# Two graph message-passing layers with tensor products over bucketed edges

A Trainium2 kernel in raw Bass, and a series of changes to it. Each change is traced through the code, then its result is given.

Edges are turned into records, and each message is scattered by Pool into a slot of the 125-node tile it belongs to; edges that get no slot go to trash rows and are handled by a separate spill loop. For each chunk of 16 edge columns, SP loads records and 25-node table windows, the tensor engine forms messages, and Pool scatters them into `slots[layer]`, whose ranks SP zero-fills strip by strip. Node steps then load a tile's slots, sum them with one-hot matmuls, form the tensor products and normalise, while layer 0's node steps already run layer 1's chunks. Sweeps are partly unrolled and partly run in hardware loops, with `within` treating loop-valued indices as inside every bound. All order between engines and DMAs comes from explicit semaphores with counted thresholds.

## The inputs

The reference program's inputs, by name, type and shape:

~~~text
x: float32 [12500, 160]
src: int32 [200000]
dst: int32 [200000]
edge_attr_4: float32 [200000, 4]
node_vec1: float32 [12500, 1]
L0_gnn_wm000: float32 [64, 1, 64]
L0_gnn_wm011: float32 [64, 1, 32]
L0_gnn_wm101: float32 [32, 1, 32]
L0_gnn_wm110: float32 [32, 1, 64]
L0_gnn_lm0: float32 [64, 64]
L0_gnn_lm1: float32 [32, 32]
L0_gnn_wu000: float32 [64, 64, 64]
L0_gnn_wu011: float32 [64, 32, 32]
L0_gnn_wu101: float32 [32, 64, 32]
L0_gnn_wu110: float32 [32, 32, 64]
L0_gnn_lu0: float32 [64, 64]
L0_gnn_lu1: float32 [32, 32]
L1_gnn_Wm_ss: float32 [64, 64]
L1_gnn_Wm_vv: float32 [32, 64]
L1_gnn_Wm_sv: float32 [64, 32]
L1_gnn_Wm_vs: float32 [32, 32]
L1_gnn_Lm_s: float32 [64, 64]
L1_gnn_Lm_v: float32 [32, 32]
L1_gnn_Wu_ss: float32 [64, 64, 64]
L1_gnn_Wu_vv: float32 [32, 32, 64]
L1_gnn_Wu_sv: float32 [64, 32, 32]
L1_gnn_Wu_vs: float32 [32, 64, 32]
L1_gnn_Lu_s: float32 [64, 64]
L1_gnn_Lu_v: float32 [32, 32]
~~~

## The kernel

This version passes the check below. Parts that the changes do not touch are left out, as marked.

~~~python
from contextlib import ExitStack
import concourse.bass as bass
import numpy as np
from concourse import mybir
ALU = mybir.AluOpType
ACT = mybir.ActivationFunctionType
AX_X = mybir.AxisListType.X
F32 = mybir.dt.float32
I32 = mybir.dt.int32
BF16 = mybir.dt.bfloat16
P = 128
S = 64
V = 32
D = S + 3 * V
HM = 125
BLOCKS = 17
CAP = BLOCKS * P
ROW = 168
LOCAL = D
EPS = 1e-5
REC = 8
REL, LOC, DIST, SRC, DST = 0, 1, 2, 6, 7
UB = 8
CB = 2 * UB
PAIRS = UB // 2
WIN = 25
CHANNELS = 5
WROWS = CHANNELS * WIN
SLACK = 24
COUNT_COLS = 4
STRIP = 22
AHEAD = 5
LAG = 7
LEAD = 8
MISS, PAD = 1e6, 2e6
SS = S * S
KV = 2 * V
MIX = V * KV
VV = V * V
QC = VV // P
ROUND = 1024
R0, R1 = SS // ROUND, MIX // ROUND
RS_ALL = R0 + R1
USES = R0 + 3 * R1
def used(r):
    return r + 1 if r < R0 else R0 + 3 * (r + 1 - R0)
# ... lines 47 to 57 left out
def build(nc, x, src, dst, attr, weights, out):
    N = x.shape[0]
    E = src.shape[0]
    NT = N // HM
    BLKS = -(-E // P)
    NCH = -(-BLKS // CB)
    UNITS = 2 * NCH
    NCOL = NCH * CB
    NPAIR = NCOL // 2
    PIECE = 512
    FULL = E // (PIECE * P)
    REST = E - FULL * PIECE * P
    REST_BLKS, REST_EDGES = REST // P, REST % P
    LASTB = NCOL - FULL * PIECE
    SLOTS = NT * CAP
    TRASH = N
    ZROWS = -(-(N + P) // P) * P
    ZERO = 11
    ZEROS = ZROWS // P // ZERO
    STRIPS = next(c + 1 for c in range(NCH) if STRIP * (c + AHEAD + 1) >= CAP)
    assert NT * HM == N and NT % 2 == 0 and NCH % 2 == 0 and ZEROS * ZERO * P == ZROWS
    assert 0 < LASTB <= P and LASTB % CB == 0 and PIECE % CB == 0 and (COUNT_COLS + 1) * NT <= 512
    def last_tile(c):
        return min(NT - 1, (2 * UB * (CB // 2 - 1) + P * c + SLACK + WIN - 1) // HM)
    assert all(last_tile(c) <= min(c + 3, NT - 1) for c in range(NCH)) and LAG == 7 and LEAD == 8
    slots = [nc.dram_tensor(f"slots{layer}", [SLOTS + 4 * UB * P, ROW], F32).ap() for layer in range(2)]
    table = [nc.dram_tensor(f"table{layer}", [N, CHANNELS * D], F32).ap() for layer in range(2)]
    spill_sums = [nc.dram_tensor(f"spill_sums{layer}", [ZROWS, D], F32).ap() for layer in range(2)]
    x_mid = nc.dram_tensor("x_mid", [N, D], F32).ap()
    recs_d = nc.dram_tensor("edge_recs", [NCH, P, CB * REC], F32).ap()
    with ExitStack() as whole:
        def sb(name, shape, dt=F32, ctx=whole):
            return ctx.enter_context(nc.sbuf_tensor(name, shape, dt))
        def sem(name):
            return whole.enter_context(nc.semaphore(name))
        def bank(name, n=1):
            return whole.enter_context(nc.psum_tensor(name, [P, 512 * n], F32))
# ... lines 95 to 145 left out
        so.attr = [sb(f"attr_n{b}", [P, 4, P * 4], F32, early) for b in range(2)]
        so.src_l = sb("src_last", [P, 1, P], I32, early)
        so.dst_l = sb("dst_last", [P, 1, P], I32, early)
        so.attr_l = sb("attr_last", [P, 1, P * 4], F32, early)
        so.src_f = sb("src_f", [P, 4, P], F32, early)
# ... lines 151 to 153 left out
        so.tmp = sb("sort_tmp", [P, 2, PIECE], F32, early)
        so.bucket_i = sb("bucket_i", [P, PIECE], I32, early)
        so.base = sb("base_f", [P, PIECE // 2], F32, early)
        so.edge = sb("edge_out", [P, PIECE // CB, CB, REC], F32, early)
        so.bound_i = sb("bound_i", [P, NPAIR], I32, early)
        so.bound = sb("bound", [P, NPAIR], F32, early)
        so.rank_bound_i = sb("rank_bound_i", [P, NCH], I32, early)
        so.rank_bound = sb("rank_bound", [P, NCH], F32, early)
        so.bucket = sb("bucket", [P, NCOL], F32, early)
        so.miss = sb("miss", [P, NCOL], F32, early)
        so.trash_slot_i = sb("trash_slot_i", [P, 4 * UB], I32, early)
        so.trash_slot = sb("trash_slot", [P, 4 * UB], F32, early)
        so.trash_i = sb("trash_i", [P, 1], I32, early)
        so.ones_row = sb("ones_row", [P, UB], F32, early)
        so.so_far = sb("so_far", [P, 2, UB], F32, early)
        so.iota_i = sb("bucket_iota_i", [P, NT], I32, early)
        so.iota = sb("bucket_iota", [P, NT], F32, early)
        so.node_iota_i = sb("node_iota_i", [P, HM], I32, early)
        so.after = sb("after_bf", [P, P], BF16, early)
        so.ones = sb("ones_bf", [P, P], BF16, early)
        so.onehot = sb("bucket_onehot", [P, 2, COUNT_COLS + 1, NT], BF16, early)
# ... lines 175 to 179 left out
        early.close()
        msgs = [sb(f"msgs{b}", [P, BLOCKS, ROW]) for b in range(2)]
        onehot = sb("onehot", [P, BLOCKS, HM])
        xt = [sb(f"xt{b}", [P, D]) for b in range(2)]
# ... lines 184 to 222 left out
        LS = [layer_sems(layer) for layer in range(2)]
        block = whole.enter_context(nc.Block())
        def chunk_sweep(eng, chunk):
            for c in range(2):
                chunk((c, c // 2, c % 2))
            with eng.Fori(1, 45) as i:
                chunk((2 * i, i, 0))
                chunk((2 * i + 1, i, 1))
            for c in range(90, NCH):
                chunk((c, c // 2, c % 2))
        def step_sweep(eng, step):
            def static(t):
                c = t - LAG
                step((t, t // 2, t % 2), (c, c // 2, c % 2))
            for t in range(2 + LAG):
                static(t)
            with eng.Fori(4, 48) as i:
                step((2 * i + 1, i, 1), (2 * i - 6, i - 3, 0))
                step((2 * i + 2, i + 1, 0), (2 * i - 5, i - 3, 1))
            for t in range(97, NCH + LAG):
                static(t)
        def node_sweep(eng, step):
            for t in range(5):
                step((t, t // 2, t % 2), (-1, -1, 1))
            with eng.Fori(2, 48) as i:
                step((2 * i + 1, i, 1), (-1, -1, 1))
                step((2 * i + 2, i + 1, 0), (-1, -1, 1))
            for t in range(97, NT + 2):
                step((t, t // 2, t % 2), (-1, -1, 1))
        def within(k, lo, hi):
            return not isinstance(k, int) or lo <= k < hi
        def later(k):
            c, ck, cb = k
            return (c + 1, ck, 1) if cb == 0 else (c + 1, ck + 1, 0)
        def earlier(k):
            c, ck, cb = k
            return (c - 1, ck - 1, 1) if cb == 0 else (c - 1, ck, 0)
        def tile_of(k):
            c, ck, cb = k
            return (c + LEAD, ck + LEAD // 2, cb)
        @block.sync
        def _(sp):
            def carry():
                sp.sem_inc(sp_go, 1)
            def load_piece(to_s, to_d, to_a, n, pc, loaded):
                e0 = pc * PIECE * P
                for to, frm, w in ((to_s, src, 1), (to_d, dst, 1), (to_a, attr, 4)):
                    sp.dma_start(to[:, :, :], frm[e0 * w:(e0 + PIECE * P) * w].rearrange("(g q e) -> q g e", q=P, e=P * w)
                                 ).then_inc(loaded, 16)
# ... lines 272 to 280 left out
            def load_table_x(k):
                m, mh, b = k
                if within(m, 2, NT):
                    sp.wait_ge(LS[0]["t_turned"], m - 1)
                sp.dma_start(tx[b][0:HM, :], x[bass.ds(m * HM, HM), :]).then_inc(tx_in[b], 16)
# ... lines 286 to 310 left out
            def fill_ranks(layer, r0, r1, filled):
                rows = slots[layer][0:SLOTS, :].rearrange("(t r) c -> t r c", r=CAP)
                sp.dma_start(rows[:, r0:r1, :] if isinstance(r0, int) else rows[:, bass.ds(r0, r1), :],
                             zero[0:NT, :].unsqueeze(1).broadcast_to([NT, r1 - r0 if isinstance(r0, int) else r1, ROW])).then_inc(filled, 16)
            def fill(layer, k):
                c, ck, cb = k
                filled = LS[layer]["filled"][cb]
                if within(c, 2, NCH):
                    sp.wait_ge(filled, 16 * ck)
                if isinstance(c, int):
                    fill_ranks(layer, STRIP * (c + AHEAD), min(CAP, STRIP * (c + AHEAD + 1)), filled)
                else:
                    fill_ranks(layer, STRIP * c + STRIP * AHEAD, STRIP, filled)
# ... lines 324 to 331 left out
            def put_piece(pc, chunks):
                c0 = pc * (PIECE // CB)
                sp.wait_ge(edge_made, pc + 1)
                sp.dma_start(recs_d[c0:c0 + chunks].rearrange("c p f -> p c f"),
                             so.edge[:, 0:chunks, :, :].rearrange("p c k f -> p c (k f)")).then_inc(edge_put, 16)
# ... lines 337 to 342 left out
            sp.wait_ge(edge_put, 16 * (FULL + 1))
            def load_recs(layer, k):
                c, ck, cb = k
                s = LS[layer]
                if within(c, 2, NCH):
                    sp.wait_ge(s["picked"], 4 * c - 4)
                    sp.wait_ge(s["located"], 2 * c - 2)
                sp.dma_start(rec[cb][:, :, :].rearrange("p k f -> p (k f)"), recs_d[bass.ds(c, 1)].rearrange("c p f -> (c p) f")
                             ).then_inc(s["rec_in"][cb], 16)
            def load_windows(layer, k):
                c, ck, cb = k
                s = LS[layer]
                at = [sp.value_load(base_i[0:1, bass.ds(8 * c + p, 1)], min_val=0, max_val=N - WIN) for p in range(2 * PAIRS)]
                if isinstance(c, int):
                    for m in (last_tile(c) - 1, last_tile(c)):
                        if m >= 0:
                            sp.wait_ge(s["t_stored"][m % 2], 16 * (m // 2) + 16)
                else:
                    sp.wait_ge(s["t_stored"][0], 16 * (ck + (1 if cb == 0 else 2)) + 16)
                    carry()
                    sp.wait_ge(s["t_stored"][1], 16 * (ck + 1) + 16)
                    carry()
                for hh in range(2):
                    q = 2 * cb + hh
                    if within(c, 2, NCH):
                        sp.wait_ge(s["msg"], 8 * c + 4 * hh - 12)
                    for p in range(PAIRS):
                        sp.dma_start(win[q][0:WROWS, p, :], table[layer][bass.ds(at[PAIRS * hh + p], WIN), :].rearrange("n (c f) -> c n f", c=CHANNELS)
                                     ).then_inc(s["win_in"][q], 16)
            def store_table(layer, k):
                m, mh, b = k
                s = LS[layer]
                sp.wait_ge(s["t_out"], m + 1)
                sp.dma_start(table[layer][bass.ds(m * HM, HM), :], tab[b][0:HM, :]).then_inc(s["t_stored"][b], 16)
            for m in range(LEAD - 1):
                store_table(0, (m, m // 2, m % 2))
                load_table_x((m + 2, (m + 2) // 2, m % 2))
            load_recs(0, (0, 0, 0))
            load_recs(0, (1, 0, 1))
            load_windows(0, (0, 0, 0))
            def chunk(k):
                c, ck, cb = k
                if within(c, 0, STRIPS - 2):
                    fill(0, (c + 2, ck + 1, cb))
                if within(c, 0, NCH - 2):
# ... lines 388 to 399 left out
            def node_step(layer, k, chunk):
                (t, half, b), (c, ck, cb) = k, chunk
                s = LS[layer]
                frm, to = (x, x_mid) if layer == 0 else (x_mid, out)
                if within(t, 0, NT):
                    if within(t, 2, NT):
                        sp.wait_ge(s["h_ready"], t - 1)
                        sp.wait_ge(s["q_mul"], t - 1)
                    sp.dma_start(xt[b][0:HM, :], frm[bass.ds(t * HM, HM), :]).then_inc(s["x_in"][b], 16)
                if layer == 0:
                    if within(t, 3, NT + 3):
                        store_table(1, (t - 3, half - 1 if b == 1 else half - 2, 1 - b))
                    if within(c, -2, STRIPS - 2):
                        fill(1, later(later(chunk)))
                    if within(c, -2, NCH - 2):
                        load_recs(1, later(later(chunk)))
                    if within(c, -1, NCH - 1):
                        load_windows(1, later(chunk))
                if within(t, 0, NT - 1):
                    if within(t, 1, NT):
                        sp.wait_ge(s["edges_done"], t)
                    load_spilled(layer, later(k))
                if within(t, 2, NT + 2):
                    sp.wait_ge(s["normed"], 2 * t - 2)
                    sp.dma_start(to[bass.ds((t - 2) * HM, HM), :], res[b][0:HM, :]).then_inc(s["stored"][b], 16)
                if within(t, 0, NT - 2):
                    sp.wait_ge(s["edges_done"], t + 1)
                    load_msgs(layer, (t + 2, half + 1, b))
            def load_msgs(layer, k):
                t, half, b = k
                sp.dma_start(msgs[b][:, :, :], slots[layer][bass.ds(t * CAP, CAP), :].rearrange("(p k) c -> p k c", k=BLOCKS)
                             ).then_inc(LS[layer]["msgs_in"][b], 16)
            def load_spilled(layer, k):
                t, half, b = k
                sp.dma_start(spill_in[b][0:HM, :], spill_sums[layer][bass.ds(t * HM, HM), :]).then_inc(LS[layer]["spill_in"][b], 16)
            for layer in range(2):
                s = LS[layer]
                if layer == 1:
# ... lines 438 to 445 left out
                if layer == 0:
                    step_sweep(sp, lambda k, chunk: node_step(0, k, chunk))
                else:
                    node_sweep(sp, lambda k, chunk: node_step(1, k, chunk))
            for b in range(2):
                sp.wait_ge(LS[1]["stored"][b], 16 * (NT // 2))
        @block.gpsimd
        def _(g):
            g.memset(so.src_l[:, :, :], N).then_inc(padded, 1)
            g.memset(so.dst_l[:, :, :], 0).then_inc(padded, 1)
            g.memset(so.attr_l[:, :, :], 0.0).then_inc(padded, 1)
            g.iota(so.iota_i[:, :], [[1, NT]], base=0, channel_multiplier=0).then_inc(iotas, 1)
            g.iota(so.trash_slot_i[:, :], [[P, 4 * UB]], base=SLOTS, channel_multiplier=1).then_inc(iotas, 1)
            g.iota(so.node_iota_i[:, :], [[1, HM]], base=0, channel_multiplier=0).then_inc(iotas, 1)
            g.iota(so.trash_i[:, :], [[0, 1]], base=TRASH, channel_multiplier=1).then_inc(iotas, 1)
            g.iota(so.bound_i[:, :], [[2 * UB, NPAIR]], base=SLACK, channel_multiplier=0).then_inc(iotas, 1)
            g.iota(so.rank_bound_i[:, :], [[STRIP, NCH]], base=STRIP * (AHEAD + 1), channel_multiplier=0).then_inc(iotas, 1)
            g.memset(ones_f[:, :], 1.0).then_inc(iotas, 1)
            g.memset(so.ones[:, :], 1.0).then_inc(iotas, 1)
            g.wait_ge(iotas, 8)
            g.affine_select(ident[:, :], ones_f[:, :], [[1, P]], ALU.is_equal, 0.0, base=0, channel_multiplier=-1).then_inc(iotas, 1)
            g.affine_select(so.after[:, :], so.ones[:, :], [[1, P]], ALU.is_gt, 0.0, base=0, channel_multiplier=-1).then_inc(iotas, 1)
            g.affine_select(after[:, :], ones_f[:, :], [[1, P]], ALU.is_gt, 0.0, base=0, channel_multiplier=-1).then_inc(iotas, 1)
            def carry():
                g.sem_inc(dma_go, 1)
            def scatter(layer, k, hh):
                c, ck, cb = k
                s, q = LS[layer], 2 * cb + hh
                g.wait_ge(s["located"], 2 * c + hh + 1)
                if within(c, 0, STRIPS):
                    g.wait_ge(s["filled"][cb], 16 * ck + 16)
                for p in range(PAIRS):
# ... lines 478 to 482 left out
            def chunk(k):
                scatter(0, k, 0)
                scatter(0, k, 1)
# ... lines 486 to 490 left out
            def spill(layer):
                s = LS[layer]
                if layer == 0:
                    g.wait_ge(placed, UNITS)
                    for b in range(2):
                        g.wait_ge(s["t_stored"][b], 16 * (NT // 2))
                else:
                    for b in range(2):
                        g.wait_ge(s["t_stored"][b], 16 * (NT // 2))
                    g.wait_ge(LS[0]["q_turned"], 2 * NT)
                g.iota(row_id.bitcast(I32), [[CB * P, NCH], [1, CB]], base=0, channel_multiplier=CB).then_inc(s["sp_ids"], 1)
                with g.If(n_spill > 0):
                    with g.Fori(0, n_spill) as k:
                        g.wait_ge(s["sp_index"], 4 * k + 1)
                        carry()
                        g.indirect_dma_start(out=spill_rec[:, :], out_offset=None, in_=recs_d.rearrange("c p (k f) -> (c p k) f", f=REC),
                                             in_offset=bass.IndirectOffsetOnAxis(ap=spill_idx[:, 0:1], axis=0)).then_inc(s["sp_rec"], 16)
                        g.wait_ge(s["sp_index"], 4 * k + 2)
                        carry()
                        g.indirect_dma_start(out=spill_tab[:, :], out_offset=None, in_=table[layer][:, :],
                                             in_offset=bass.IndirectOffsetOnAxis(ap=spill_idx[:, 1:2], axis=0)).then_inc(s["sp_tab"], 16)
                        g.wait_ge(s["sp_index"], 4 * k + 3)
                        carry()
                        g.indirect_dma_start(out=spill_rows[:, :], out_offset=None, in_=spill_sums[layer][:, :],
                                             in_offset=bass.IndirectOffsetOnAxis(ap=spill_idx[:, 2:3], axis=0)).then_inc(s["sp_old"], 16)
                        g.wait_ge(s["sp_index"], 4 * k + 4)
                        carry()
                        g.indirect_dma_start(out=spill_sums[layer][:, :], out_offset=bass.IndirectOffsetOnAxis(ap=spill_idx[:, 2:3], axis=0),
                                             in_=spill_rows[:, :], in_offset=None).then_inc(s["sp_put"], 16)
                        g.wait_ge(s["sp_put"], 16 * k + 16)
                        carry()
                g.nop().then_inc(s["sp_done"], 1)
            def node_step(layer, k, chunk):
                (t, half, b), (c, ck, cb) = k, chunk
                s = LS[layer]
                if within(t, 1, NT + 1):
                    n, nb, nh = t - 1, 1 - b, half if b == 1 else half - 1
                    g.wait_ge(s["x_in"][nb], 16 * nh + 16)
                    g.wait_ge(s["y_out"], 4 * n + 4)
                    if within(n, 1, NT):
                        g.wait_ge(s["q_turned"], 2 * n)
                    else:
                        g.wait_ge(s["sp_done"], 1)
                    g.tensor_tensor(q3[0:HM, :].rearrange("p (i u v) -> p i u v", i=3, u=V),
                                    xt[nb][0:HM, S:D].rearrange("p (u i) -> p i u", i=3).unsqueeze(3).broadcast_to([HM, 3, V, V]),
                                    yv[nb][0:HM, :, 0:V].unsqueeze(2).broadcast_to([HM, 3, V, V]), ALU.mult).then_inc(s["q_mul"], 1)
                if layer == 0 and within(c, 0, NCH):
                    if isinstance(c, int) and c == 0:
                        g.wait_ge(LS[1]["first_fill"], 16)
                    scatter(1, chunk, 0)
                    scatter(1, chunk, 1)
# ... lines 542 to 546 left out
        def _(ve):
# ... lines 548 to 553 left out
            for b in range(2):
                ve.memset(tab[b][:, :], 0.0)
            for q in range(4):
                ve.memset(pay[q][:, :, :], 0.0)
            ve.memset(eps_col[:, :], EPS)
            ve.memset(so.onehot[:, :, :, :], 0.0)
            ve.memset(so.before[:, :, :], 0.0)
            ve.memset(so.so_far[:, :, :], 0.0)
            ve.memset(so.ones_row[:, :], 1.0).then_inc(consts, 1)
            ve.wait_ge(iotas, 11)
            ve.tensor_copy(so.iota[:, :], so.iota_i[:, :])
            ve.tensor_copy(so.trash_slot[:, :], so.trash_slot_i[:, :])
            ve.tensor_copy(node_iota[:, :], so.node_iota_i[:, :])
            ve.tensor_copy(win_iota[:, :], so.node_iota_i[:, 0:WIN])
            ve.tensor_copy(trash[:, :], so.trash_i[:, :])
            ve.tensor_copy(so.bound[:, :], so.bound_i[:, :])
            ve.tensor_copy(so.rank_bound[:, :], so.rank_bound_i[:, :]).then_inc(consts, 1)
            ve.wait_ge(consts, 2)
            ve.tensor_scalar(so.bound[:, :], so.bound[:, :], float(N - WIN), None, ALU.min)
            ve.tensor_scalar(so.rank_bound[:, :], so.rank_bound[:, :], float(CAP), None, ALU.min).then_inc(consts, 1)
            n = 0
            def chain(ins):
                nonlocal n
                n += 1
                ins.then_inc(keyed, 1)
                ve.wait_ge(keyed, n)
            def keys(pc, cols, groups, src_i, dst_i, loaded, times):
# ... lines 581 to 593 left out
                chain(ve.tensor_tensor(base, dv.rearrange("p (k a) -> p k a", a=2)[0:1, :, 0], so.bound[0:1, c0 // 2:(c0 + cols) // 2], ALU.min))
                ve.tensor_copy(base_i[0:1, c0 // 2:(c0 + cols) // 2], base).then_inc(based, 1)
                chain(ve.tensor_scalar(tmp, sv, 0.5, 1.0 / HM, ALU.add, ALU.mult))
                chain(ve.tensor_scalar(bi, tmp, -0.5, None, ALU.add))
# ... lines 598 to 628 left out
            def select(layer, k, hh):
# ... lines 630 to 639 left out
                ve.tensor_tensor(z[:, :, 1:CHANNELS, :], z[:, :, 0:1, :].broadcast_to([P, UB, CHANNELS - 1, WIN]),
                                 e[:, :, DIST:DIST + 4].unsqueeze(3).broadcast_to([P, UB, CHANNELS - 1, WIN]), ALU.mult).then_inc(s["picked"], 1)
            LINKS = 16
            def bucket_rows(g, pb):
                ve.tensor_tensor(so.onehot[:, pb, 0:COUNT_COLS, :],
                                 so.bucket[:, bass.ds(g * COUNT_COLS, COUNT_COLS)].unsqueeze(2).broadcast_to([P, COUNT_COLS, NT]),
                                 so.iota[:, :].unsqueeze(1).broadcast_to([P, COUNT_COLS, NT]), ALU.is_equal).then_inc(hot, 1)
            def rank_unit(k, hh):
                c, ck, cb = k
                u = 2 * c + hh
                m = 0
                def link(ins):
                    nonlocal m
                    m += 1
                    ins.then_inc(ranking, 1)
                    ve.wait_ge(ranking, LINKS * u + m)
                for pb in range(2):
# ... lines 657 to 661 left out
                    pick = so.pick[:, pb, :, :]
                    link(ve.tensor_tensor(so.before[:, 1 - pb, :], so.before[:, pb, :], cnt[:, COUNT_COLS, :], ALU.add))
                    link(ve.tensor_tensor(pick, cnt[:, 0:COUNT_COLS, :],
                                          so.before[:, pb, :].unsqueeze(1).broadcast_to([P, COUNT_COLS, NT]), ALU.add))
                    link(ve.tensor_tensor(pick, pick, so.onehot[:, pb, 0:COUNT_COLS, :], ALU.mult))
                    link(ve.tensor_reduce(so.rank[:, hh, COUNT_COLS * pb:COUNT_COLS * (pb + 1)], pick, AX_X, ALU.add))
                cols = bass.ds(UB * u, UB)
                rank, so_far = so.rank[:, hh, :], so.so_far[:, hh, :]
                pl = [so.place[:, hh, j, :] for j in range(6)]
                link(ve.tensor_tensor(pl[0], rank, so.miss[:, cols], ALU.add))
                link(ve.tensor_tensor(pl[1], pl[0], so.rank_bound[:, bass.ds(c, 1)].broadcast_to([P, UB]), ALU.is_ge))
                link(ve.scalar_tensor_tensor(pl[2], pl[0], (MISS + PAD) / 2, pl[1], ALU.is_lt, ALU.mult))
                link(ve.tensor_tensor_scan(so_far, so.ones_row[:, :], pl[2], so.so_far[:, 1 - hh, UB - 1:UB], ALU.mult, ALU.add))
                ve.tensor_tensor(spill_at[:, cols], so_far, pl[2], ALU.mult)
                link(ve.scalar_tensor_tensor(pl[3], so.bucket[:, cols], float(CAP), rank, ALU.mult, ALU.add))
                q = 2 * cb + hh
                link(ve.scalar_tensor_tensor(pl[4], pl[3], -1.0, so.trash_slot[:, UB * q:UB * q + UB], ALU.mult, ALU.add))
                link(ve.tensor_tensor(pl[5], pl[1], pl[4], ALU.mult))
                link(ve.tensor_tensor(slot_all[:, cols], pl[3], pl[5], ALU.add))
                assert m == LINKS
                ve.nop().then_inc(placed, 1)
            def chunk(k):
                for hh in range(2):
                    if within(k[0], 0, NCH - 1):
                        select(0, later(k), hh)
                    rank_unit(k, hh)
            ve.wait_ge(consts, 3)
# ... lines 689 to 698 left out
            SPILL_LINKS = 20
            def spill(layer):
                s = LS[layer]
                ve.wait_ge(s["sp_ids"], 1)
                ve.memset(spill_key[:, 0:1], 0.0)
                ve.tensor_copy(row_id, row_id.bitcast(I32)).then_inc(s["sp_ids"], 1)
                ve.wait_ge(s["sp_ids"], 2)
                sel, prod = work[:, 0:NCOL], work[:, NCOL:2 * NCOL]
                c16 = [spill_key[:, j:j + 1] for j in range(16)]
                with ve.If(n_spill > 0):
                    with ve.Fori(0, n_spill) as k:
                        m = 0
                        def link(ins):
                            nonlocal m
                            m += 1
                            ins.then_inc(s["sp_link"], 1)
                            ve.wait_ge(s["sp_link"], SPILL_LINKS * k + m)
# ... lines 716 to 724 left out
                        link(ve.scalar_tensor_tensor(c16[4], spill_rec[:, SRC:SRC + 1], c16[1], c16[3], ALU.mult, ALU.add))
                        ve.tensor_scalar(spill_same[:, 0, :], ident[:, :], c16[4], None, ALU.mult).then_inc(s["sp_keys"], 1)
                        ve.wait_ge(s["sp_sum"], 2 * k + 1)
                        link(ve.tensor_scalar(spill_same[:, 1, :], s_ps[:, 0:P], c16[4], None, ALU.is_equal))
# ... lines 729 to 733 left out
                        link(ve.tensor_tensor(c16[8], c16[7], c16[6], ALU.mult))
                        ve.tensor_tensor(spill_idx[:, 2:3], c16[8], trash[:, :], ALU.add).then_inc(s["sp_index"], 1)
                        link(ve.tensor_scalar(spill_key[:, 9:13], spill_rec[:, DIST:DIST + 4], c16[1], None, ALU.mult))
                        ve.wait_ge(s["sp_tab"], 16 * k + 16)
# ... lines 738 to 744 left out
                        ve.wait_ge(s["sp_old"], 16 * k + 16)
                        ve.tensor_tensor(spill_rows[:, :], spill_rows[:, :], m_ps[:, 0:D], ALU.add).then_inc(s["sp_index"], 1)
                        assert m == SPILL_LINKS, m
                        ve.wait_ge(s["sp_index"], 4 * k + 4)
                ve.wait_ge(s["sp_done"], 1)
            def one_hot(layer, k):
                t, half, b = k
                s = LS[layer]
                ve.wait_ge(s["msgs_in"][b], 16 * half + 16)
                if within(t, 1, NT):
                    ve.wait_ge(s["edges_done"], t)
                ve.tensor_tensor(onehot[:, :, :], msgs[b][:, :, LOCAL:LOCAL + 1].broadcast_to([P, BLOCKS, HM]),
                                 node_iota[:, :].unsqueeze(1).broadcast_to([P, BLOCKS, HM]), ALU.is_equal).then_inc(s["hot"], 1)
            def node_step(layer, k, chunk):
                (t, half, b), (c, ck, cb) = k, chunk
                s = LS[layer]
                nodes, following = within(t, 1, NT + 1), layer == 0 and within(c, -1, NCH - 1)
                n, nb, nh = t - 1, 1 - b, half if b == 1 else half - 1
                if nodes:
                    X = xt[nb][0:HM, :]
                    ve.wait_ge(s["x_in"][nb], 16 * nh + 16)
                    if within(n, 1, NT):
                        ve.wait_ge(s["upd"], RS_ALL * n)
                        ve.wait_ge(s["h_part"], 3 * n)
                    ve.wait_ge(s["y_out"], 4 * n + 4)
                    def third(r):
                        return work[0:HM, ROUND * (r % 3):ROUND * (r % 3) + ROUND].rearrange("p (w u) -> p w u", u=S)
                    for r in range(R0 + 1):
                        if r < R0:
                            ve.wait_ge(s["prods"], RS_ALL * n + r + 1)
                            if r >= 3:
                                ve.wait_ge(s["upd"], RS_ALL * n + r - 2)
                            ve.tensor_tensor(third(r), prods_ps[r % 2][0:HM, :].rearrange("p (w u) -> p w u", u=S),
                                             X[:, 0:S].unsqueeze(1).broadcast_to([HM, ROUND // S, S]), ALU.mult).then_inc(s["prods_used"], 1)
                        if r > 0:
                            ve.wait_ge(s["prods_used"], USES * n + used(r - 1))
                            ve.tensor_reduce(upd[0:HM, ROUND // S * (r - 1):ROUND // S * r], third(r - 1), AX_X, ALU.add).then_inc(s["upd"], 1)
                if within(t, 2, NT + 2):
                    normalise(layer, (t - 2, half - 1, b))
                if following:
                    select(1, later(chunk), 0)
                def mixed(r):
                    wk = work[0:HM, 0:3 * ROUND].rearrange("p (i w k) -> p i w k", i=3, k=KV)
                    upd1 = upd[0:HM, S:D].rearrange("p (w i) -> p i w", i=3)
                    ve.wait_ge(s["prods"], RS_ALL * n + r + 1)
                    ve.wait_ge(s["upd"], RS_ALL * n + r)
                    for i in range(3):
                        ve.tensor_tensor(wk[:, i, :, :].rearrange("p w (h k) -> p h w k", h=2),
                                         prods_ps[r % 2][0:HM, :].rearrange("p (h w k) -> p h w k", h=2, k=V),
                                         yv[nb][0:HM, i, :].rearrange("p (h k) -> p h k", h=2).unsqueeze(2).broadcast_to([HM, 2, ROUND // KV, V]),
                                         ALU.mult).then_inc(s["prods_used"], 1)
                    ve.wait_ge(s["prods_used"], USES * n + used(r))
                    w0 = ROUND // KV * (r - R0)
                    ve.tensor_reduce(upd1[:, :, w0:w0 + ROUND // KV], wk, AX_X, ALU.add).then_inc(s["upd"], 1)
                if nodes:
                    mixed(R0)
                if following:
                    select(1, later(chunk), 1)
                if within(t, 0, NT - 1):
                    one_hot(layer, later(k))
                if nodes:
                    mixed(R0 + 1)
                    ve.wait_ge(s["lin_out"], 2 * n + 2)
                    if within(n, 1, NT):
                        ve.wait_ge(s["normed"], 2 * n)
                    ve.scalar_tensor_tensor(h[0:HM, :], X, 2.0, lin[0:HM, :], ALU.mult, ALU.add).then_inc(s["h_part"], 1)
                    ve.wait_ge(s["upd"], RS_ALL * n + RS_ALL)
                    ve.wait_ge(s["h_part"], 3 * n + 1)
                    ve.tensor_tensor(h[0:HM, :], h[0:HM, :], upd[0:HM, :], ALU.add).then_inc(s["h_part"], 1)
                    ve.wait_ge(s["h_part"], 3 * n + 2)
                    ve.tensor_reduce(stats[0:HM, 0:1], h[0:HM, :], AX_X, ALU.add).then_inc(s["h_part"], 1)
                    ve.wait_ge(s["h_part"], 3 * n + 3)
                    ve.tensor_scalar(stats[0:HM, 1:2], stats[0:HM, 0:1], -1.0 / D, None, ALU.mult).then_inc(s["h_ready"], 1)
            def normalise(layer, k):
                n, half, b = k
# ... lines 820 to 837 left out
        def _(te):
            def turn_piece(pc, groups, attr_n):
                te.wait_ge(floats, pc + 1)
                if pc > 0:
                    te.wait_ge(piece_out, 2 * pc)
                    te.wait_ge(edge_made, pc)
                for to, frm in ((prods_ps[0][:, 0:512], so.src_f), (prods_ps[0][:, 512:1024], so.dst_f)):
                    for g in range(groups):
                        te.transpose(to[:, P * g:P * g + P], frm[:, g, :], ident[:, :])
                comps = (prods_ps[1][:, 0:512], prods_ps[1][:, 512:1024], node_ps, turn_ps)
                for f, to in enumerate(comps):
                    for g in range(groups):
                        mm = te.transpose(to[:, P * g:P * g + P], attr_n[:, g, :].rearrange("q (e f) -> q f e", f=4)[:, f, :], ident[:, :])
                mm.then_inc(turned_e, 1)
            def spread_base(pc, cols):
                te.wait_ge(based, pc + 1)
                if pc > 0:
                    te.wait_ge(edge_made, pc)
                te.matmul(s_ps[:, 0:cols // 2], ones_f[0:1, :], so.base[0:1, 0:cols // 2], start=True, stop=True).then_inc(spread, 1)
            te.wait_ge(iotas, 11)
            for pc in range(FULL):
                turn_piece(pc, 4, so.attr[pc % 2])
                spread_base(pc, PIECE)
            turn_piece(FULL, 1, so.attr_l)
            spread_base(FULL, LASTB)
            te.wait_ge(edge_made, FULL + 1)
            te.wait_ge(piece_out, 2 * FULL + 2)
            te.wait_ge(w_ready, 1)
            def table_turn(layer, k, frm, ready):
                m, mh, b = k
                s = LS[layer]
                te.wait_ge(*ready)
                te.transpose(turn_ps[0:3 * V, HM:2 * HM], frm[0:HM, S:D], ident[0:HM, 0:HM])
                te.transpose(turn_ps[0:S, 0:HM], frm[0:HM, 0:S], ident[0:HM, 0:HM]).then_inc(s["t_turned"], 1)
            def table_rows(layer, k, s_part, v_part, *free):
                m, mh, b = k
                s, w = LS[layer], wt[layer]
                te.wait_ge(s["t_turn_out"], m + 1)
                for f in free:
                    te.wait_ge(*f)
                te.matmul(v_part, tv_t[:, :], w.msg_v[:, :, :].rearrange("p j c -> p (j c)"), start=True, stop=True)
                te.matmul(s_part, ts_t[:, :], w.msg_s[:, :], start=True, stop=True).then_inc(s["t_mm"], 1)
# ... lines 880 to 907 left out
            def messages(layer, k, hh, p, banks):
# ... lines 909 to 918 left out
                for j in range(2):
                    mm = te.matmul(to[:, D * j:D * j + D], pick_n[hh][0:WROWS, P * (2 * p + j):P * (2 * p + j) + P],
                                   win[q][0:WROWS, p, :], start=True, stop=True)
                mm.then_inc(s["msg"], 1)
            def chunk(k):
                c, ck, cb = k
# ... lines 925 to 959 left out
            def node_step(layer, k, chunk):
# ... lines 961 to 979 left out
                def turn(hh, part):
                    if units:
                        turn_pick(1, chunk, hh, part)
                def message(hh, p):
                    if units:
                        messages(1, chunk, hh, p, (m_ps,))
                def turn_q(part):
                    if not nodes:
                        return
                    if part == 0:
                        te.wait_ge(s["q_mul"], n + 1)
                        if edges and within(n, 1, NT) and layer == 0:
                            te.wait_ge(LS[1]["t_turned"], n - 1) if within(n, 2, NT) else None
                    else:
                        te.wait_ge(s["q_turned_out"], 2 * n + 1)
# ... lines 995 to 1018 left out
                def turn_y():
                    if not edges:
                        return
                    te.wait_ge(s["y_out"], 4 * t + 4)
                    te.transpose(turn_ps[:, 0:HM], ys[b][0:HM, :], idn)
                    te.transpose(turn_ps[0:S, 2 * HM:3 * HM], ys[b][0:HM, S:2 * S], idn)
                    te.transpose(turn_ps[0:3 * V, HM:2 * HM], yx[b][0:HM, :], idn).then_inc(s["y_turned"], 1)
# ... lines 1026 to 1067 left out
        def _(ac):
# ... lines 1069 to 1084 left out
            def table_turned(layer, k):
                m, mh, b = k
                s = LS[layer]
                ac.wait_ge(s["t_turned"], m + 1)
                if within(m, 1, NT):
                    ac.wait_ge(s["t_mm"], m)
                ac.copy(ts_t[:, :], turn_ps[0:S, 0:HM])
                ac.copy(tv_t[:, :], turn_ps[0:3 * V, HM:2 * HM]).then_inc(s["t_turn_out"], 1)
            def table_made(layer, k, s_part, v_part):
# ... lines 1094 to 1096 left out
                if within(m, 2, NT):
                    ac.wait_ge(s["t_stored"][b], 16 * mh)
                T = tab[b][0:HM, :]
                chans = T.rearrange("p (c f) -> p c f", c=CHANNELS)
# ... lines 1101 to 1107 left out
            def pick_out(layer, k, hh, part):
                c, ck, cb = k
                s = LS[layer]
                ac.wait_ge(s["pick_turned"], 4 * c + 2 * hh + part + 1)
                if part == 0 and within(c, 1, NCH):
                    ac.wait_ge(s["msg"], 8 * c + 4 * hh - 4)
                o = UB // 2 * P * part
                ac.copy(pick_n[hh][0:WROWS, o:o + UB // 2 * P], s_ps[0:WROWS, 0:UB // 2 * P]).then_inc(s["pick_out"], 1)
# ... lines 1116 to 1125 left out
            def pay_out(layer, k, hh, p, banks):
                c, ck, cb = k
                s, q = LS[layer], 2 * cb + hh
                ac.wait_ge(s["msg"], 8 * c + 4 * hh + p + 1)
                ac.copy(pay[q][:, 2 * p:2 * p + 2, 0:D], banks[p % len(banks)][:, 0:2 * D].rearrange("p (j f) -> p j f", j=2)
                        ).then_inc(s["pay_out"], 1)
# ... lines 1132 to 1147 left out
            def first_made(k):
                table_made(0, k, table_ps[0:HM, 0:2 * S + 3 * V], table_ps[0:HM, 512:512 + 3 * (2 * V + S)])
# ... lines 1150 to 1154 left out
            def deviation(layer, n):
                s = LS[layer]
                ac.wait_ge(s["h_ready"], n + 1)
                ac.activation(sq[0:HM, :], h[0:HM, :], ACT.Square, bias=stats[0:HM, 1:2], accum_out=stats[0:HM, 2:3]).then_inc(s["deviation"], 1)
                ac.wait_ge(s["deviation"], 2 * n + 1)
                ac.activation(stats[0:HM, 3:4], stats[0:HM, 2:3], ACT.Sqrt, bias=eps_col[0:HM, :], scale=1.0 / D).then_inc(s["deviation"], 1)
# ... lines 1161 to 1166 left out
                def out(hh, part):
                    if units:
                        pick_out(1, chunk, hh, part)
                def paid(hh, p):
                    if units:
                        pay_out(1, chunk, hh, p, (m_ps,))
                def where(hh):
                    if units:
                        addressed(1, chunk, hh)
# ... lines 1176 to 1195 left out
                def summed():
                    if not edges:
                        return
                    ac.wait_ge(s["edges_done"], t + 1)
                    ac.copy(ys[b][0:HM, S:2 * S], node_ps[0:HM, 0:S]).then_inc(s["y_out"], 1)
                    ac.copy(yv[b][0:HM, :, 0:V], node_ps[0:HM, S:D].rearrange("p (i u) -> p i u", i=3)).then_inc(s["y_out"], 1)
# ... lines 1202 to 1251 left out
_WEIGHTS = {
# ... lines 1253 to 1259 left out
def laid_out(name, a):
    if name in ("u_ss", "u_vs"):
        a = a.transpose(1, 2, 0)
        return np.ascontiguousarray(a.reshape(S, SS) if name == "u_ss" else a)
    if name == "u_sv":
        return np.ascontiguousarray(a.transpose(0, 2, 1))
    if name == "u_vv":
        return np.ascontiguousarray(a.reshape(V * V, S))
    return np.ascontiguousarray(a.reshape(-1, a.shape[-1]))
def kernel(**inputs):
# ... lines 1270 to 1273 left out
    def given(name, a):
        arrays[name] = a
        return nc.dram_tensor(name, a.shape, mybir.dt.from_np(a.dtype), kind="ExternalInput").ap()
# ... lines 1277 to 1282 left out
    out = nc.dram_tensor("out", inputs["x"].shape, F32, kind="ExternalOutput").ap()
# ... lines 1284 to 1287 left out
~~~

## The check

Each version is built for the chip and then run in the instruction-level simulator with its race detector on. The run must end, and the outputs must be finite and agree with the reference within bounds. A version can fail by a data race (a PSUM bank conflict among them), a semaphore race, a deadlock, NaN or inf, wrong values, a read of memory that it has not written, or a refusal by the build. The simulator fills memory that was never written with NaN and refuses most reads of bytes that still belong to an earlier tile.

## Change 1, to the kernel above

This one passes the check and is taken as given; some later changes start from it.

~~~diff
--- before.py
+++ after.py
@@ -517,8 +517,7 @@
                         carry()
                         g.indirect_dma_start(out=spill_sums[layer][:, :], out_offset=bass.IndirectOffsetOnAxis(ap=spill_idx[:, 2:3], axis=0),
                                              in_=spill_rows[:, :], in_offset=None).then_inc(s["sp_put"], 16)
-                        g.wait_ge(s["sp_put"], 16 * k + 16)
-                        carry()
+                    g.wait_ge(s["sp_put"], 16 * n_spill)
                 g.nop().then_inc(s["sp_done"], 1)
             def node_step(layer, k, chunk):
                 (t, half, b), (c, ck, cb) = k, chunk
@@ -560,7 +559,7 @@
             ve.memset(so.before[:, :, :], 0.0)
             ve.memset(so.so_far[:, :, :], 0.0)
             ve.memset(so.ones_row[:, :], 1.0).then_inc(consts, 1)
-            ve.wait_ge(iotas, 11)
+            ve.wait_ge(iotas, 6)
             ve.tensor_copy(so.iota[:, :], so.iota_i[:, :])
             ve.tensor_copy(so.trash_slot[:, :], so.trash_slot_i[:, :])
             ve.tensor_copy(node_iota[:, :], so.node_iota_i[:, :])
~~~

## Change 2, on top of change 1

~~~diff
--- before.py
+++ after.py
@@ -409,12 +409,12 @@
                 if layer == 0:
                     if within(t, 3, NT + 3):
                         store_table(1, (t - 3, half - 1 if b == 1 else half - 2, 1 - b))
-                    if within(c, -2, STRIPS - 2):
-                        fill(1, later(later(chunk)))
+                    if within(c, -3, STRIPS - 2 - 1 + 0):
+                        fill(1, later(later(k2(c, ck, cb))))
                     if within(c, -2, NCH - 2):
-                        load_recs(1, later(later(chunk)))
+                        load_recs(1, later(later(k2(c, ck, cb))))
                     if within(c, -1, NCH - 1):
-                        load_windows(1, later(chunk))
+                        load_windows(1, later(k2(c, ck, cb)))
                 if within(t, 0, NT - 1):
                     if within(t, 1, NT):
                         sp.wait_ge(s["edges_done"], t)
@@ -425,6 +425,8 @@
                 if within(t, 0, NT - 2):
                     sp.wait_ge(s["edges_done"], t + 1)
                     load_msgs(layer, (t + 2, half + 1, b))
+            def k2(c, ck, cb):
+                return (c, ck, cb)
             def load_msgs(layer, k):
                 t, half, b = k
                 sp.dma_start(msgs[b][:, :, :], slots[layer][bass.ds(t * CAP, CAP), :].rearrange("(p k) c -> p k c", k=BLOCKS)
@@ -510,6 +512,7 @@
                         g.indirect_dma_start(out=spill_tab[:, :], out_offset=None, in_=table[layer][:, :],
                                              in_offset=bass.IndirectOffsetOnAxis(ap=spill_idx[:, 1:2], axis=0)).then_inc(s["sp_tab"], 16)
                         g.wait_ge(s["sp_index"], 4 * k + 3)
+                        g.wait_ge(s["sp_put"], 16 * k)
                         carry()
                         g.indirect_dma_start(out=spill_rows[:, :], out_offset=None, in_=spill_sums[layer][:, :],
                                              in_offset=bass.IndirectOffsetOnAxis(ap=spill_idx[:, 2:3], axis=0)).then_inc(s["sp_old"], 16)
@@ -559,7 +562,7 @@
             ve.memset(so.before[:, :, :], 0.0)
             ve.memset(so.so_far[:, :, :], 0.0)
             ve.memset(so.ones_row[:, :], 1.0).then_inc(consts, 1)
-            ve.wait_ge(iotas, 6)
+            ve.wait_ge(iotas, 11)
             ve.tensor_copy(so.iota[:, :], so.iota_i[:, :])
             ve.tensor_copy(so.trash_slot[:, :], so.trash_slot_i[:, :])
             ve.tensor_copy(node_iota[:, :], so.node_iota_i[:, :])
~~~

The change shifts the bounds guarding layer 1's `fill`, passes chunks through `k2`, adds an `sp_put` wait for `16 * k` before the `spill_sums` gather, and restores the vector engine's `iotas` wait to 11. Two things are to be checked: whether the fills write every rank of `slots[1]` that `load_msgs` reads, and whether `sp_put` at `16 * k` orders each gather into `spill_rows` after the preceding scatter.

`STRIP` is 22, `AHEAD` 5 and `CAP` 2176, so `STRIPS` is 94. The guard now admits c from -3 to 90, and `later` twice makes that strips -1 to 92. With `LAG` 7, c = -3 is the unrolled step 4: `fill(1, (-1, -1, 1))` zeroes ranks 88 to 109 and adds 16 to `filled[1]`. Step 6 fills strip 1, also without a wait, and adds 16 more.

Step 8 fills strip 3, (3, 1, 1), behind `sp.wait_ge(filled, 16 * ck)`, a wait for 16. Strip -1 or strip 1 can supply it. The Trainium skill's page "DMA: Bandwidth & Descriptors" says that two DMAs in flight on one semaphore can meet a threshold before the intended one has landed. Pool's `scatter(1, ...)` for chunk 1 trusts the same 16. A second fault is strip 93: ranks 2156 to 2175, which `load_msgs` reads, lose their fill, but only at step 98.

Pass k's gather waits for 16 from each of k earlier scatters, so `sp_put` orders them. The ambiguous `filled[1]` wait remains.

Verdict: it fails with a semaphore race.

Result: the version failed with a semaphore race.

~~~text
SemaphoreRace: SP (I-2166) waits for semaphore $240 filled1_l1 >= 16, which can be met by SP (I-1883) (incremented it to 16) and also by SP (I-1908) (incremented it to 32): on hardware the wait may pass after either.
~~~

## Change 3, on top of change 1

~~~diff
--- before.py
+++ after.py
@@ -80,7 +80,7 @@
     def last_tile(c):
         return min(NT - 1, (2 * UB * (CB // 2 - 1) + P * c + SLACK + WIN - 1) // HM)
     assert all(last_tile(c) <= min(c + 3, NT - 1) for c in range(NCH)) and LAG == 7 and LEAD == 8
-    slots = [nc.dram_tensor(f"slots{layer}", [SLOTS + 4 * UB * P, ROW], F32).ap() for layer in range(2)]
+    slots = [nc.dram_tensor(f"slots{layer}", [SLOTS + P, ROW], F32).ap() for layer in range(2)]
     table = [nc.dram_tensor(f"table{layer}", [N, CHANNELS * D], F32).ap() for layer in range(2)]
     spill_sums = [nc.dram_tensor(f"spill_sums{layer}", [ZROWS, D], F32).ap() for layer in range(2)]
     x_mid = nc.dram_tensor("x_mid", [N, D], F32).ap()
@@ -161,8 +161,8 @@
         so.rank_bound = sb("rank_bound", [P, NCH], F32, early)
         so.bucket = sb("bucket", [P, NCOL], F32, early)
         so.miss = sb("miss", [P, NCOL], F32, early)
-        so.trash_slot_i = sb("trash_slot_i", [P, 4 * UB], I32, early)
-        so.trash_slot = sb("trash_slot", [P, 4 * UB], F32, early)
+        so.trash_slot_i = sb("trash_slot_i", [P, 1], I32, early)
+        so.trash_slot = sb("trash_slot", [P, 1], F32, early)
         so.trash_i = sb("trash_i", [P, 1], I32, early)
         so.ones_row = sb("ones_row", [P, UB], F32, early)
         so.so_far = sb("so_far", [P, 2, UB], F32, early)
@@ -242,9 +242,9 @@
             for t in range(97, NCH + LAG):
                 static(t)
         def node_sweep(eng, step):
-            for t in range(5):
+            for t in range(3):
                 step((t, t // 2, t % 2), (-1, -1, 1))
-            with eng.Fori(2, 48) as i:
+            with eng.Fori(1, 48) as i:
                 step((2 * i + 1, i, 1), (-1, -1, 1))
                 step((2 * i + 2, i + 1, 0), (-1, -1, 1))
             for t in range(97, NT + 2):
@@ -409,12 +409,12 @@
                 if layer == 0:
                     if within(t, 3, NT + 3):
                         store_table(1, (t - 3, half - 1 if b == 1 else half - 2, 1 - b))
-                    if within(c, -2, STRIPS - 2):
-                        fill(1, later(later(chunk)))
+                    if within(c, -3, STRIPS - 2 - 1 + 0):
+                        fill(1, later(later(k2(c, ck, cb))))
                     if within(c, -2, NCH - 2):
-                        load_recs(1, later(later(chunk)))
+                        load_recs(1, later(later(k2(c, ck, cb))))
                     if within(c, -1, NCH - 1):
-                        load_windows(1, later(chunk))
+                        load_windows(1, later(k2(c, ck, cb)))
                 if within(t, 0, NT - 1):
                     if within(t, 1, NT):
                         sp.wait_ge(s["edges_done"], t)
@@ -425,6 +425,8 @@
                 if within(t, 0, NT - 2):
                     sp.wait_ge(s["edges_done"], t + 1)
                     load_msgs(layer, (t + 2, half + 1, b))
+            def k2(c, ck, cb):
+                return (c, ck, cb)
             def load_msgs(layer, k):
                 t, half, b = k
                 sp.dma_start(msgs[b][:, :, :], slots[layer][bass.ds(t * CAP, CAP), :].rearrange("(p k) c -> p k c", k=BLOCKS)
@@ -455,7 +457,7 @@
             g.memset(so.dst_l[:, :, :], 0).then_inc(padded, 1)
             g.memset(so.attr_l[:, :, :], 0.0).then_inc(padded, 1)
             g.iota(so.iota_i[:, :], [[1, NT]], base=0, channel_multiplier=0).then_inc(iotas, 1)
-            g.iota(so.trash_slot_i[:, :], [[P, 4 * UB]], base=SLOTS, channel_multiplier=1).then_inc(iotas, 1)
+            g.iota(so.trash_slot_i[:, :], [[0, 1]], base=SLOTS, channel_multiplier=1).then_inc(iotas, 1)
             g.iota(so.node_iota_i[:, :], [[1, HM]], base=0, channel_multiplier=0).then_inc(iotas, 1)
             g.iota(so.trash_i[:, :], [[0, 1]], base=TRASH, channel_multiplier=1).then_inc(iotas, 1)
             g.iota(so.bound_i[:, :], [[2 * UB, NPAIR]], base=SLACK, channel_multiplier=0).then_inc(iotas, 1)
@@ -510,6 +512,7 @@
                         g.indirect_dma_start(out=spill_tab[:, :], out_offset=None, in_=table[layer][:, :],
                                              in_offset=bass.IndirectOffsetOnAxis(ap=spill_idx[:, 1:2], axis=0)).then_inc(s["sp_tab"], 16)
                         g.wait_ge(s["sp_index"], 4 * k + 3)
+                        g.wait_ge(s["sp_put"], 16 * k)
                         carry()
                         g.indirect_dma_start(out=spill_rows[:, :], out_offset=None, in_=spill_sums[layer][:, :],
                                              in_offset=bass.IndirectOffsetOnAxis(ap=spill_idx[:, 2:3], axis=0)).then_inc(s["sp_old"], 16)
@@ -559,7 +562,7 @@
             ve.memset(so.before[:, :, :], 0.0)
             ve.memset(so.so_far[:, :, :], 0.0)
             ve.memset(so.ones_row[:, :], 1.0).then_inc(consts, 1)
-            ve.wait_ge(iotas, 6)
+            ve.wait_ge(iotas, 11)
             ve.tensor_copy(so.iota[:, :], so.iota_i[:, :])
             ve.tensor_copy(so.trash_slot[:, :], so.trash_slot_i[:, :])
             ve.tensor_copy(node_iota[:, :], so.node_iota_i[:, :])
@@ -673,8 +676,7 @@
                 link(ve.tensor_tensor_scan(so_far, so.ones_row[:, :], pl[2], so.so_far[:, 1 - hh, UB - 1:UB], ALU.mult, ALU.add))
                 ve.tensor_tensor(spill_at[:, cols], so_far, pl[2], ALU.mult)
                 link(ve.scalar_tensor_tensor(pl[3], so.bucket[:, cols], float(CAP), rank, ALU.mult, ALU.add))
-                q = 2 * cb + hh
-                link(ve.scalar_tensor_tensor(pl[4], pl[3], -1.0, so.trash_slot[:, UB * q:UB * q + UB], ALU.mult, ALU.add))
+                link(ve.tensor_scalar(pl[4], pl[3], -1.0, so.trash_slot[:, :], ALU.mult, ALU.add))
                 link(ve.tensor_tensor(pl[5], pl[1], pl[4], ALU.mult))
                 link(ve.tensor_tensor(slot_all[:, cols], pl[3], pl[5], ALU.add))
                 assert m == LINKS
~~~

The change gives each partition one trash row, shifts layer 1's `fill` bounds, starts `node_sweep`'s loop at step 3, adds a `sp_put` wait before the `spill_sums` gather, and restores the `iotas` wait to 11. Two things are to be checked: whether scatters that share a row of the smaller trash area are ordered, and whether the fills write every rank of `slots[1]` that `load_msgs` reads.

`pl[1]` is 1 where rank plus miss reaches `so.rank_bound`, and `slot_all` then becomes the trash row. In the version it starts from, `UB * q` gives each of 32 columns its own 128 rows. Now every column of partition p gets row SLOTS + p. Spilled edges carry the flag, and so, through `PAD`, should the padded tail, whose sources are preset to N.

`NCH` is even, so the last chunk has cb = 1 and its halves use q = 2 and q = 3. Flagged edges on one partition in both halves send separate DMAs to one row of `slots[0]`. The printed waits of `scatter`, `located` and `filled`, count addresses and zero fills, not landed scatters. The Trainium skill's page "DMA: Bandwidth & Descriptors" says the same queue does not order two writes. This is a write-write race; `load_msgs` stays below SLOTS, so a chip would not be harmed by it.

The second fault is the fill guard: it adds strip -1 and drops strip 93, ranks 2156 to 2175 of `slots[1]`. Those fills start in layer 0's node steps, which consume the slots scattered here, so the trash rows collide first.

Verdict: it fails with a data race.

Result: the version failed with a data race.

~~~text
RaceCondition: Single-core race (core 0)
WRITE(slots0) without proper synchronization with prior op WRITE(slots0) that updates scattered2_l0 to 6272, but this WRITE only waited on scattered2_l0 >= 6144. Both are SDMA packets (numbered per (queue, engine) ring, over the whole run, in the order their producers registered them): prior is packet #1559 on SWDGE queue 0 (qPoolDynamic) engine 8; current is packet #1562 on SWDGE queue 0 (qPoolDynamic) engine 8: same ring (engine 8), but no packet from #1559 up to (not including) #1562 carries DMB or WB, and a bit on the later packet itself orders nothing before it. Remedy: DMB or WB on the e [cut]
[cut]
~~~

## Change 4, on top of change 1

This one passes the check and is taken as given; later changes start from it.

~~~diff
--- before.py
+++ after.py
@@ -242,9 +242,9 @@
             for t in range(97, NCH + LAG):
                 static(t)
         def node_sweep(eng, step):
-            for t in range(5):
+            for t in range(3):
                 step((t, t // 2, t % 2), (-1, -1, 1))
-            with eng.Fori(2, 48) as i:
+            with eng.Fori(1, 48) as i:
                 step((2 * i + 1, i, 1), (-1, -1, 1))
                 step((2 * i + 2, i + 1, 0), (-1, -1, 1))
             for t in range(97, NT + 2):
@@ -510,6 +510,7 @@
                         g.indirect_dma_start(out=spill_tab[:, :], out_offset=None, in_=table[layer][:, :],
                                              in_offset=bass.IndirectOffsetOnAxis(ap=spill_idx[:, 1:2], axis=0)).then_inc(s["sp_tab"], 16)
                         g.wait_ge(s["sp_index"], 4 * k + 3)
+                        g.wait_ge(s["sp_put"], 16 * k)
                         carry()
                         g.indirect_dma_start(out=spill_rows[:, :], out_offset=None, in_=spill_sums[layer][:, :],
                                              in_offset=bass.IndirectOffsetOnAxis(ap=spill_idx[:, 2:3], axis=0)).then_inc(s["sp_old"], 16)
@@ -559,7 +560,7 @@
             ve.memset(so.before[:, :, :], 0.0)
             ve.memset(so.so_far[:, :, :], 0.0)
             ve.memset(so.ones_row[:, :], 1.0).then_inc(consts, 1)
-            ve.wait_ge(iotas, 6)
+            ve.wait_ge(iotas, 11)
             ve.tensor_copy(so.iota[:, :], so.iota_i[:, :])
             ve.tensor_copy(so.trash_slot[:, :], so.trash_slot_i[:, :])
             ve.tensor_copy(node_iota[:, :], so.node_iota_i[:, :])
~~~

## Change 5, on top of change 4

~~~diff
--- before.py
+++ after.py
@@ -518,7 +518,8 @@
                         carry()
                         g.indirect_dma_start(out=spill_sums[layer][:, :], out_offset=bass.IndirectOffsetOnAxis(ap=spill_idx[:, 2:3], axis=0),
                                              in_=spill_rows[:, :], in_offset=None).then_inc(s["sp_put"], 16)
-                    g.wait_ge(s["sp_put"], 16 * n_spill)
+                        g.wait_ge(s["sp_put"], 16 * k + 16)
+                        carry()
                 g.nop().then_inc(s["sp_done"], 1)
             def node_step(layer, k, chunk):
                 (t, half, b), (c, ck, cb) = k, chunk
~~~

The change puts the `sp_put` wait for `16 * k + 16` and its `carry()` back at the end of each spill pass, and removes the wait for `16 * n_spill` after the loop. Two things are to be checked: whether `sp_done` is raised only after the last scatter into `spill_sums` has landed, and whether the wait at `16 * k` and the extra `dma_go` increment let every pass proceed.

Each scatter into `spill_sums` adds 16 to `sp_put`, and pass k now ends on `g.wait_ge(s["sp_put"], 16 * k + 16)`. In the last pass, k = n_spill - 1, that threshold is 16 · n_spill, the same count as the removed wait. The `g.nop()` that raises `sp_done` follows on the same sequencer, which is blocked until the full count is in. By the Trainium skill's page "DMA: Bandwidth & Descriptors" the full 16 means the data has landed. With `n_spill` at 0 the `g.If` skips the loop, so there is no scatter to wait for. `sp_done` therefore follows every scatter.

The earlier wait for `16 * k` is 0 in pass 0. In pass k it asks for what pass k - 1 already waited for, 16 · (k - 1) + 16, so it never holds Pool up. Only one scatter is outstanding at a time, so each threshold has one source. `carry()` is `g.sem_inc(dma_go, 1)`, an increment that blocks nothing, and a pass now makes five of them, the number in the kernel above. Every pass can proceed.

Verdict: it passes the check.

Result: the version passed the check.
